# A change to a kernel

A Trainium2 kernel in raw Bass. Each change is traced through the code before it is run; then its result is given, and at the end why.

## The inputs

From the reference program:

~~~python
kernel_name = 'mk_adaln_ffn_d1_seqx_r2_5ca7ce'
_drawn_inputs = setup_inputs
def setup_inputs(seed: int=0):
    np.random.seed(seed)
    _w = jnp.asarray
    def _rec_inputs():
        import jax
        import jax.numpy as jnp
        _rk = jax.random.key(seed)
        x = -7.109e-05 + 0.9999 * jax.random.normal(jax.random.fold_in(_rk, 1), (32, 128, 2048), jnp.float32)
        _lenS = 128 - jax.random.randint(jax.random.fold_in(_rk, 7), (32,), 0, max(1, 128 // 4) + 1, jnp.int32)
        _lenS2 = 128 - jax.random.randint(jax.random.fold_in(_rk, 8), (32,), 0, max(1, 128 // 4) + 1, jnp.int32)
        itok_B_0_30 = jax.random.randint(jax.random.fold_in(_rk, 11), (32,), 0, 31, jnp.int32)
        return (x, itok_B_0_30)
    x, itok_B_0_30 = _rec_inputs()
    def _L0_cond_setup():
        import jax, jax.numpy as jnp
        import numpy as np
        B, C, D, T, S = (64, 128, 128, 2048, 32)
        key = jax.random.key(seed)
        k1, k2, k3 = jax.random.split(key, 3)
        x = jax.random.normal(k1, (B, C, T), dtype=jnp.float32)
        subjects = jax.random.randint(k2, (B,), 0, S, dtype=jnp.int64)
        weights = jax.random.normal(k3, (S, C, D), dtype=jnp.float32) * (1.0 / np.sqrt(C))
        return {'x': x, 'subjects': subjects, 'weights': weights}
    _L0_cond_all = _L0_cond_setup()
    _L0_cond_in = {k: v for k, v in _L0_cond_all.items() if k in ('weights',)}
    del _L0_cond_all
    def _L0_ffn_setup():
        import jax, jax.numpy as jnp
        import numpy as np
        BATCH, TOK, DIM, OUT = (4, 1024, 2048, 2048)
        E, R, TOP_K = (8, 16, 2)
        SCALING = 16.0 / R
        key = jax.random.key(seed)
        ks = jax.random.split(key, 6)
        return {'x': jax.random.normal(ks[0], (BATCH, TOK, DIM), dtype=jnp.float32), 'W_base': jax.random.normal(ks[1], (OUT, DIM), dtype=jnp.float32) / np.sqrt(DIM), 'b_base': jax.random.normal(ks[2], (OUT,), dtype=jnp.float32) * 0.01, 'W_gate': jax.random.normal(ks[3], (E, DIM), dtype=jnp.float32) * 0.01, 'A': jax.random.normal(ks[4], (E, R, DIM), dtype=jnp.float32) / np.sqrt(DIM), 'B': jax.random.normal(ks[5], (OUT, OUT // OUT * R * 0 + R), dtype=jnp.float32)[None].repeat(E, 0) * 0.0 + jax.random.normal(ks[5], (E, OUT, R), dtype=jnp.float32) * 0.02}
    _L0_ffn_all = _L0_ffn_setup()
    _L0_ffn_in = {k: v for k, v in _L0_ffn_all.items() if k in ('W_base', 'b_base', 'W_gate', 'A', 'B')}
    del _L0_ffn_all
    return {'x': x, 'itok_B_0_30': itok_B_0_30, 'L0_cond_weights': _L0_cond_in['weights'], 'L0_ffn_W_base': _L0_ffn_in['W_base'], 'L0_ffn_b_base': _L0_ffn_in['b_base'], 'L0_ffn_W_gate': _L0_ffn_in['W_gate'], 'L0_ffn_A': _L0_ffn_in['A'], 'L0_ffn_B': _L0_ffn_in['B']}
def setup_inputs(seed=0):
    import zlib
    import numpy as np
    out = dict(_drawn_inputs(seed))
    spreads = {}
    factors = {'L0_ffn_b_base': 8.0}
    for name, (base, spread) in spreads.items():
        noise = np.random.default_rng([zlib.crc32(name.encode()), seed]).standard_normal(out[name].shape)
        drawn = base * np.exp(spread * noise) if base else spread * noise
        out[name] = jnp.asarray(drawn.astype(out[name].dtype))
    for name, factor in factors.items():
        out[name] = (out[name] * factor).astype(out[name].dtype)
    return out
~~~

## The kernel

This version passes the check below. Parts that the changes do not touch are left out, as marked.

~~~python
from contextlib import ExitStack
import concourse.bass as bass
from concourse import mybir
P = 128
NB = 32
T = 2048
O = 2048
NP = NB // 2
KH = T // 2
C4 = 4
Q = C4 * P
NSTEP = 2 * NP
E, R = 8, 16
ER = E * R
HW = ER + E
NU = 8
# ... lines 17 to 32 left out
AX_X = mybir.AxisListType.X
NPROD = 7
A11, S1, A12, S2, A22, S4, S3 = range(NPROD)
B11, T1, B21, T2, T4, B22, T3 = range(NPROD)
U_A11, U_S1, U_A12, U_A22 = range(4)
SLOTS = 9
WHOLE = 3
NXR = 6
def adaln_ffn_kernel(nc, x, idx, w_cond, w_base, b_base, w_gate, a_lora, b_lora, out):
    part_dram = nc.dram_tensor("part_scratch", [NB, P, O], F32, kind="Internal").ap()
    h_dram = nc.dram_tensor("h_scratch", [NP, P, 2 * HW], F32, kind="Internal").ap()
    ft_dram = nc.dram_tensor("ft_scratch", [P, 3 * 2 * C4 * HW], F16, kind="Internal").ap()
    bt_dram = nc.dram_tensor("bt_scratch", [P, 2 * O], F16, kind="Internal").ap()
    wt_dram = nc.dram_tensor("wt_scratch", [NPROD, 2, P, 2, C4, Q], F16, kind="Internal").ap()
    inv_dram = nc.dram_tensor("inv_scratch", [P, O], BF16, kind="Internal").ap()
    with ExitStack() as ctx:
        def sb(name, shape, dt=F32):
            return ctx.enter_context(nc.sbuf_tensor(name, shape, dt))
        def bank(name):
            return ctx.enter_context(nc.psum_tensor(name, [P, Q], F32))
        def sem(name):
            return ctx.enter_context(nc.semaphore(name))
        TT = sb("TT", [P, NPROD, 2, 2, C4, Q], F16)
        FT = sb("FT", [P, 3, 2, C4 * HW], F16)
        BT = sb("BT", [P, 2, O], F16)
# ... lines 58 to 63 stand in the diff
        AF = sb("a_full", [P, 4, Q])
        SO = sb("s_parts", [P, SLOTS, 2, C4, P], F16)
        XR = sb("x_res", [P, NXR, Q])
        PC = sb("p_copies", [P, 3, Q])
        TM = sb("t_sums", [P, 2, Q])
# ... lines 69 to 75 left out
        pieces = late_words[:, 0:1344].bitcast(F16).rearrange("p (i q n) -> p i q n", i=NPIECE, q=NPROD)
# ... lines 77 to 93 left out
        y_inv = sb("y_inv", [P, 2, 2])
# ... lines 95 to 123 left out
        BX = [bank("bank_x0"), bank("bank_x1")]
        BY = [bank("bank_y0"), bank("bank_y1")]
        BZ = bank("bank_z")
        BD = bank("bank_d")
        BC = bank("bank_c")
        BH = bank("bank_h")
        def bank_of(g, i):
            if g == NU // 2:
                return (BX[1], BD)[i % 2]
            if g > NU // 2:
                return (BX[1], BD, BZ, BY[0])[i]
            return (BX[0], BX[1], BY[0], BY[1])[i]
# ... lines 136 to 189 left out
        xr_in = [sem(f"xr{i}_in") for i in range(NXR)]
        xr_out = [sem(f"xr{i}_out") for i in range(NXR)]
# ... lines 192 to 206 left out
        t_in = [[sem(f"t{i}_{q}_in") for q in range(NPROD)] for i in range(2)]
# ... lines 208 to 212 left out
        dve_chain = sem("dve_chain")
# ... lines 214 to 220 left out
        xp_lo = sem("xp_lo")
# ... lines 222 to 226 left out
        prod_done = sem("prod_done")
        p_copied = sem("p_copied")
        t_done = sem("t_done")
        r_ready = sem("r_ready")
        r_added = sem("r_added")
# ... lines 232 to 241 left out
        d_added = sem("d_added")
        last_added = sem("last_added")
# ... lines 244 to 275 left out
        def pair(n):
            return n % NP, n // NP
        def quads(t):
            return t.rearrange("p (c n) -> p c n", c=C4)
        def t_dst(q, u, part):
            s, r = u // 4, u % 4
# ... lines 282 to 295 stand in the diff
            return C4 * g + c + 1
        def piece(g, c, part):
            return (2 * (C4 * g + c) + part) % NPIECE
        def piece_turn(g, c, part):
            return 16 * ((2 * (C4 * g + c) + part) // NPIECE + 1)
        def xr_slot(m):
# ... lines 302 to 309 stand in the diff
        block = ctx.enter_context(nc.Block())
        @block.sync
        def _(sp):
            def load_x(n):
                p, k = pair(n)
                sp.dma_start(X[:, :, :], x[2 * p:2 * p + 2, :, k * KH:(k + 1) * KH].rearrange("b p t -> p b t")
# ... lines 316 to 321 left out
            def load_rows(g):
                k, u = g // NU, g % NU
                s, r = u // 4, u % 4
                for i in range(2):
                    o = s * KH + i * Q + r * P
                    at = (2 * g + i) % 4 + 4 * (g // (NU // 2))
                    sp.dma_start(rows_of(g, i), w_base[o:o + P, k * KH:(k + 1) * KH]).then_inc(stage_in[at], 16)
            def load_rows_ahead(g, chunks):
                s, r = g // 4, g % 4
                for i in range(2):
                    o = s * KH + i * Q + r * P
# ... lines 333 to 337 left out
            def store_piece(g, c, part):
                s, r = g // 4, g % 4
                sp.wait_ge((bg_hi, bg_lo)[part], n_chunk(g, c))
                at = piece(g, c, part)
                sp.dma_start(wt_dram[:, s, :, part, c, r * P:(r + 1) * P].rearrange("q p n -> p q n"), pieces[:, at, :, :]
                             ).then_inc(bg_out[at], 16)
            def store_inv(g):
                s, r = g // 4, g % 4
                sp.wait_ge(bg_inv, g + 1)
                sp.dma_start(inv_dram[:, s * KH:(s + 1) * KH].rearrange("p (i n) -> p i n", i=2)[:, :, r * P:(r + 1) * P],
                             inv_piece.rearrange("p (i n) -> p i n", i=2)).then_inc(bg_inv_out, 16)
# ... lines 349 to 370 stand in the diff
            sp.wait_ge(idx_in, 16)
            load_x(0)
            sp.dma_start(b_staged.rearrange("p (e n) -> p e n", e=E), b_rows).then_inc(b_in, 16)
            load_rows(1)
# ... lines 375 to 379 left out
            sp.wait_ge(xp_lo, 2)
# ... lines 381 to 387 left out
            sp.wait_ge(s_lo, NPROD)
# ... lines 389 to 407 left out
            for m in range(3):
                sp.wait_ge(xr_out[xr_slot(m)], xr_turn(m))
                load_tile(m + NXR)
            sp.wait_ge(xp_lo, 4)
            load_x(2)
            for n in range(NSTEP):
                p, k = pair(n)
# ... lines 415 to 423 left out
                for j in range(4 if n == 0 else 0, 8):
# ... lines 425 to 428 left out
                    if n == NP - 1 and j == 0:
                        sp.wait_ge(bg_out[H0_PIECE], piece_turn(NU - 1, C4 - 2, 1))
# ... lines 431 to 437 left out
                    if j == 0:
# ... lines 439 to 441 left out
                        if n + 2 < NSTEP:
                            sp.wait_ge(xp_lo, 2 * (n + 2))
                            load_x(n + 2)
                        if k == 1 and n + 1 < NSTEP:
# ... lines 446 to 452 left out
                    if m > 0 and m - 1 + NXR < 8 * NSTEP:
                        last = m - 1
                        sp.wait_ge(xr_out[xr_slot(last)], xr_turn(last))
                        load_tile(last + NXR)
# ... lines 457 to 461 left out
                        load_inv(0)
                    if n == NP - 1 and j == 6:
                        sp.wait_ge(bt_out, 16)
                        sp.dma_start(BT[:, :, :].rearrange("p s o -> p (s o)"), bt_dram).then_inc(bt_in, 16)
# ... lines 466 to 472 stand in the diff
            def link(ins):
                links[0] += 1
                ins.then_inc(pool_chain, 1)
                pool.wait_ge(pool_chain, links[0])
# ... lines 477 to 483 left out
            def w_lower(g):
                u = g % NU
                for i, q in enumerate((T1, T3, T2, T4)):
                    pool.wait_ge(w_sum_hi, 4 * g + i + 1)
# ... lines 488 to 494 stand in the diff
                chunk = full[c % 2].rearrange("p (i n) -> p i n", i=8)
                pool.wait_ge(bg_copied, n_chunk(g, c))
                nc.gpsimd.tensor_tensor(chunk[:, 5, :], chunk[:, 2, :], chunk[:, 0, :], ALU.subtract)
                link(nc.gpsimd.tensor_tensor(chunk[:, 4, :], chunk[:, 0, :], chunk[:, 1, :], ALU.subtract))
                link(nc.gpsimd.tensor_tensor(chunk[:, 6, :], chunk[:, 2, :], chunk[:, 4, :], ALU.subtract))
                nc.gpsimd.tensor_tensor(chunk[:, 7, :], chunk[:, 6, :], chunk[:, 3, :], ALU.subtract).then_inc(bg_sum, 1)
            def split_f_lo(k, dst):
                pool.wait_ge(f_hi, k + 1)
                nc.gpsimd.tensor_tensor(dst[:, 0:2, 1, :].rearrange("p f (c n) -> p f c n", n=HW),
                                        F12[k].rearrange("p (f c) n -> p f c n", f=2),
                                        dst[:, 0:2, 0, :].rearrange("p f (c n) -> p f c n", n=HW), ALU.subtract)
                nc.gpsimd.tensor_tensor(dst[:, 2, 1, :].rearrange("p (c n) -> p c n", n=HW), F21[k],
                                        dst[:, 2, 0, :].rearrange("p (c n) -> p c n", n=HW),
                                        ALU.subtract).then_inc(f_lo, 1)
            def add_r(m):
                n, j = m // 8, m % 8
                if n >= NP:
                    if j >= 4:
                        pool.wait_ge(d_added, 8 * (n - NP) + j + 1)
                    else:
                        pool.wait_ge(xr_in[xr_slot(m)], xr_turn(m))
                pool.wait_ge(r_ready, m + 1)
                nc.gpsimd.tensor_tensor(XR[:, xr_slot(m), :], XR[:, xr_slot(m), :], TM[:, m % 2, :],
                                        ALU.add).then_inc(r_added, 1)
            pool.wait_ge(b_in, 16)
            for k in range(4):
                part = nc.gpsimd.tensor_copy(
                    b_columns[:, k * Q:(k + 1) * Q].rearrange("p (j e r) -> p e j r", j=NJ // 4, e=E),
                    b_staged.rearrange("p (e j r) -> p e j r", e=E, j=NJ)[:, :, k * (NJ // 4):(k + 1) * (NJ // 4), :])
            part.then_inc(b_reordered, 1)
# ... lines 525 to 528 left out
            for k in range(2):
                ins = nc.gpsimd.tensor_tensor(F21[k], F12[k][:, C4:2 * C4, :], F12[k][:, 0:C4, :], ALU.subtract)
# ... lines 531 to 546 left out
            for n in range(NSTEP):
# ... lines 548 to 559 left out
                else:
                    for j in range(8 if n < NSTEP - 1 else 7):
                        add_r(8 * n + j)
        @block.scalar
        def _(act):
            def split_x_hi(n, i):
# ... lines 566 to 574 left out
                nc.scalar.activation(XP[:, 0, i, :], X[:, i, :], ACT.Copy, scale=xw_scale[:, i:i + 1])
                nc.scalar.activation(WCP[:, 0, i, :], WC[:, i, :], ACT.Copy,
                                     scale=xw_scale[:, 2 + i:3 + i]).then_inc(xp_hi, 1)
            def copy_a(n, u):
                act.wait_ge(cond_done, 4 * n + u + 1)
                if n > 0 and u == 0:
                    act.wait_ge(s_lo, NPROD * n)
# ... lines 582 to 586 left out
                nc.scalar.activation(AF[:, u, :], BC[:, :], ACT.Copy, scale=Y_DOWN).then_inc(af_copied, 1)
            af_of = {A11: 0, S1: 1, A12: 2, S2: 0, A22: 3, S4: 2, S3: 1}
            def s_upper(n, q):
                m = NPROD * n + q
                if n == 1 and q == S1:
                    act.wait_ge(w_sum_lo, 4 * (NU - 1) + 1)
                if m >= SLOTS:
                    before = m - SLOTS
                    act.wait_ge(prod_done, n_prod(before // NPROD, 1, before % NPROD))
                if q == S2:
                    act.wait_ge(s_sums, 3 * n + 1)
                elif q == S4:
                    act.wait_ge(s_sums, 3 * n + 2)
                elif q == S3:
# ... lines 601 to 603 left out
                nc.scalar.activation(SO[:, slot(n, q), 0, :, :], quads(AF[:, af_of[q], :]), ACT.Copy).then_inc(s_hi, 1)
            def copy_p(n, s, i):
                par = n % 2
                src, q, at, row = ((BX[s], 0, 0, 0), (BY[1], 1, 1, 1), (BX[s], 3, 0, 0), (BZ, 4, 2, 1))[i]
                act.wait_ge(prod_done, n_prod(n, s, q))
# ... lines 609 to 621 stand in the diff
                for i in range(2):
                    at = (2 * g + i) % 4 + 4 * (g // (NU // 2))
                    act.wait_ge(stage_in[at], 16 * (g % (NU // 2) // 2 + 1))
                    junk_at = ((B22, B11) if g >= NU // 2 else (B11, T1))[i]
                    ins = nc.scalar.activation(TT[:, junk_at, u // 4, :, :, u % 4 * P:(u % 4 + 1) * P],
                                               rows_of(g, i).rearrange("p (a c n) -> p a c n", a=2, c=C4), ACT.Abs,
                                               accum_out=row_sum[:, g % 2, i:i + 1])
                ins.then_inc(w_sums, 1)
            def w_upper_first(g):
# ... lines 631 to 633 left out
                nc.scalar.copy(inv_w[:, s * KH:(s + 1) * KH].rearrange("p (i n) -> p i n", i=2)[:, :, r * P:(r + 1) * P],
# ... lines 635 to 638 left out
                nc.scalar.activation(c12_of(g), bank_of(g, 0)[:, :], ACT.Copy).then_inc(w_first, 1)
                upper(g, 1, B11)
            def upper(g, i, q):
                act.wait_ge(w_tr, 4 * g + i + 1)
                nc.scalar.activation(t_dst(q, g % NU, 0), quads(bank_of(g, i)[:, :]), ACT.Copy).then_inc(w_first, 1)
            def w_upper_rest(g):
                upper(g, 2, B22)
                upper(g, 3, B21)
                for i, q in enumerate((T1, T3, T2, T4)):
                    act.wait_ge(w_sum, 4 * g + i + 1)
                    if g == NU // 2:
                        if q in (T1, T3):
                            act.wait_ge(f_lo, i + 1)
                        elif q == T2:
# ... lines 653 to 655 left out
                    nc.scalar.activation(t_dst(q, g % NU, 0), quads(t_full(g, q)), ACT.Copy).then_inc(w_sum_hi, 1)
# ... lines 657 to 659 left out
            def sum_rows_ahead(g):
                if g == 0:
                    act.wait_ge(w_sum_lo, 4 * NU)
                if g > 0:
                    for part in range(2):
                        act.wait_ge(bg_out[piece(g - 1, C4 - 1, part)], piece_turn(g - 1, C4 - 1, part))
                    act.wait_ge(bg_out[piece(g - 1, C4 - 2, 1)], piece_turn(g - 1, C4 - 2, 1))
# ... lines 667 to 671 left out
            def scale_rows_ahead(g, chunks):
                act.wait_ge(bg_scaled, g + 1)
                for i in range(2):
                    act.wait_ge(bg_rows[i], 16 * n_window(g, chunks[0]))
                    rows = halves(xp_rows[:, i, :], chunks)
                    ins = nc.scalar.activation(rows, rows, ACT.Copy, scale=row_scale[:, i:i + 1])
# ... lines 678 to 683 left out
            def copy_chunk(g, c):
# ... lines 685 to 687 left out
                else:
                    act.wait_ge(s_lo, NPROD * (n_window(g, c) + 1))
                nc.scalar.activation(full[c % 2][:, 0:Q], BD[:, :], ACT.Copy).then_inc(bg_copied, 1)
            def upper_chunk(g, c):
# ... lines 692 to 696 left out
                at = piece(g, c, 0)
                if piece_turn(g, c, 0) > 16:
                    act.wait_ge(bg_out[at], piece_turn(g, c, 0) - 16)
                nc.scalar.activation(pieces[:, at, :, :], full[c % 2][:, P:8 * P].rearrange("p (q n) -> p q n", q=NPROD),
                                     ACT.Copy).then_inc(bg_hi, 1)
            def load_weights(s, q):
                act.wait_ge(prod_done, n_prod(NP - 1, s, q))
                if s == 1 and q == 0:
                    for part in range(2):
                        act.wait_ge(bg_out[piece(NU - 1, C4 - 1, part)], piece_turn(NU - 1, C4 - 1, part))
                    act.wait_ge(bg_out[piece(NU - 1, C4 - 2, 1)], piece_turn(NU - 1, C4 - 2, 1))
                act.dma_start(TT[:, q, s, :, :, :], wt_dram[SAVED.index(q), s, :, :, :, :]).then_inc(t_in[s][q], 16)
# ... lines 709 to 712 left out
            def split_f_hi(k, dst):
                nc.scalar.activation(dst[:, 0:2, 0, :].rearrange("p f (c n) -> p f c n", n=HW),
                                     F12[k].rearrange("p (f c) n -> p f c n", f=2), ACT.Copy)
                nc.scalar.activation(dst[:, 2, 0, :].rearrange("p (c n) -> p c n", n=HW), F21[k],
                                     ACT.Copy).then_inc(f_hi, 1)
            def copy_features(j):
                act.wait_ge(a_tr, j + 1)
                nc.scalar.activation(F12[j // 2][:, j % 2 * C4:(j % 2 + 1) * C4, 0:ER], quads(BZ[:, :]),
                                     ACT.Copy).then_inc(a_copied, 1)
# ... lines 722 to 752 left out
            for k in range(2):
                nc.scalar.activation(F12[k][:, :, ER:HW],
                                     BC[:, k * 8 * E:(k + 1) * 8 * E].rearrange("p (c n) -> p c n", c=8),
                                     ACT.Copy).then_inc(f_full, 1)
# ... lines 757 to 760 left out
            nc.scalar.activation(BT_first[:, 0:O], b_transposed, ACT.Copy, scale=b_scale[:, 0:1]).then_inc(b_hi, 1)
# ... lines 762 to 794 left out
            for n in range(1, NSTEP):
                more = n + 1 < NSTEP
# ... lines 797 to 826 left out
                if n >= NP:
                    act.wait_ge(hwT_filled, n - NP + 1)
                    nc.scalar.activation(hwT[:, 0, :], BD[:, 0:2 * P], ACT.Copy).then_inc(hwT_hi, 1)
# ... lines 830 to 858 left out
                else:
# ... lines 860 to 863 left out
                    if more:
# ... lines 865 to 867 left out
                    copy_p(n, 1, U2_COPY)
                    if more:
# ... lines 870 to 874 left out
                elif chunks:
                    scale_rows_ahead(g, chunks)
                copy_p(n, 1, P4_COPY)
# ... lines 878 to 883 left out
        def _(dve):
            links = [0]
            def link(ins):
                links[0] += 1
                ins.then_inc(dve_chain, 1)
                dve.wait_ge(dve_chain, links[0])
            def power_of_two(dst, src, clamp):
                link(nc.vector.tensor_scalar(clamp, src, TINY, None, ALU.max))
                link(nc.vector.tensor_scalar(dst.bitcast(U32), clamp.bitcast(U32), EXP_MASK, None, ALU.bitwise_and))
            def find_maxima(n):
# ... lines 894 to 896 left out
                nc.vector.tensor_reduce(amax[:, 0:2], X[:, :, :], AX_X, ALU.max, apply_absolute_value=True)
# ... lines 898 to 900 left out
            def find_top(n):
# ... lines 902 to 906 left out
                nc.vector.tensor_scalar(top_diag[:, :], ident[0:4, 0:4], top_pow2[:, :], None,
                                        ALU.mult).then_inc(amax_top_ready, 1)
            def scale_x(n):
# ... lines 910 to 912 left out
                nc.vector.tensor_scalar(xw_scale[:, :], rpow2[:, :], TOP_X, None, ALU.mult).then_inc(x_scaled, 1)
                nc.vector.tensor_tensor(X[:, 1, 0:Q], X[:, 1, 0:Q], X[:, 1, Q:KH], ALU.add).then_inc(xs_added, 1)
                link(nc.vector.scalar_tensor_tensor(out=y_inv[:, n % 2, :], in0=pow2[:, 0:2], scalar=Y_UNIT,
                                                    in1=pow2[:, 2:4], op0=ALU.mult, op1=ALU.mult))
            def split_x_lo(n, i):
                dve.wait_ge(xp_hi, 2 * n + i + 1)
                nc.vector.scalar_tensor_tensor(out=XP[:, 1, i, :], in0=X[:, i, :], scalar=xw_scale[:, i:i + 1],
                                               in1=XP[:, 0, i, :], op0=ALU.mult, op1=ALU.subtract)
                nc.vector.scalar_tensor_tensor(out=WCP[:, 1, i, :], in0=WC[:, i, :], scalar=xw_scale[:, 2 + i:3 + i],
                                               in1=WCP[:, 0, i, :], op0=ALU.mult, op1=ALU.subtract).then_inc(xp_lo, 1)
            af_of = {A11: 0, S1: 1, A12: 2, S2: 0, A22: 3, S4: 2, S3: 1}
            def s_lower(n, q):
                dve.wait_ge(s_hi, n_s(n, q))
                nc.vector.tensor_tensor(SO[:, slot(n, q), 1, :, :], quads(AF[:, af_of[q], :]), SO[:, slot(n, q), 0, :, :],
# ... lines 927 to 930 left out
            def sum_s4_s3(n):
                dve.wait_ge(s_sums, 3 * n + 1)
                dve.wait_ge(s_lo, n_s(n, A12))
                nc.vector.tensor_tensor(AF[:, 2, :], AF[:, 2, :], AF[:, 0, :], ALU.subtract).then_inc(s_sums, 1)
# ... lines 935 to 944 stand in the diff
                dve.wait_ge(p_copied, n_copy(n, s, copy))
                if m >= 2:
                    dve.wait_ge(r_added, m - 1)
                nc.vector.scalar_tensor_tensor(out=TM[:, m % 2, :], in0=src[:, :],
# ... lines 949 to 961 stand in the diff
                if 0 < n <= NP:
                    dve.wait_ge(h_out, 16 * n)
                for i in range(2):
                    ins = nc.vector.scalar_tensor_tensor(out=h[:, i, :], in0=BH[:, i * HW:(i + 1) * HW],
                                                         scalar=y_inv[:, n % 2, i:i + 1], in1=inv_ag[:, :],
                                                         op0=ALU.mult, op1=ALU.mult)
                if n < NP:
                    ins.then_inc(h_ready, 1)
                else:
                    link(ins)
                    dve.wait_ge(h_in, 16 * (n - NP + 1))
                    ins = nc.vector.tensor_tensor(h[:, :, :], h[:, :, :], h0[:, :, :], ALU.add)
# ... lines 974 to 977 left out
            def route_tokens(n):
# ... lines 979 to 982 left out
                link(nc.vector.scalar_tensor_tensor(out=found[:, :, :], in0=shifted[:, :, :], scalar=0.0,
                                                    in1=iota_m8[:, :, :], op0=ALU.is_equal, op1=ALU.mult))
                link(nc.vector.tensor_reduce(first[:, :, :], found[:, :, :], AX_X, ALU.min))
                link(nc.vector.tensor_tensor(pick1[:, :, :], iota_m8[:, :, :], wide(first), ALU.is_equal))
                link(nc.vector.scalar_tensor_tensor(out=rest[:, :, :], in0=pick1[:, :, :], scalar=-1e38,
                                                    in1=shifted[:, :, :], op0=ALU.mult, op1=ALU.add))
                link(nc.vector.tensor_reduce(rest_max[:, :, :], rest[:, :, :], AX_X, ALU.max))
                link(nc.vector.tensor_tensor(found[:, :, :], rest[:, :, :], wide(rest_max), ALU.is_equal))
                link(nc.vector.tensor_tensor(found[:, :, :], found[:, :, :], iota_m8[:, :, :], ALU.mult))
                link(nc.vector.tensor_reduce(first[:, :, :], found[:, :, :], AX_X, ALU.min))
                link(nc.vector.tensor_tensor(pick2[:, :, :], iota_m8[:, :, :], wide(first), ALU.is_equal))
                link(nc.vector.tensor_tensor(pick2[:, :, :], pick1[:, :, :], pick2[:, :, :], ALU.add))
                dve.wait_ge(exps_ready, n - NP + 1)
                link(nc.vector.tensor_reduce(exp_sum[:, :, :], exps[:, :, :], AX_X, ALU.add))
                link(nc.vector.reciprocal(rtop[:, :, :], exp_sum[:, :, :]))
                link(nc.vector.tensor_tensor(top_p[:, :, :], exps[:, :, :], wide(rtop), ALU.mult))
                link(nc.vector.tensor_tensor(top_p[:, :, :], top_p[:, :, :], pick2[:, :, :], ALU.mult))
                link(nc.vector.tensor_reduce(top_sum[:, :, :], top_p[:, :, :], AX_X, ALU.add))
                link(nc.vector.reciprocal(rtop[:, :, :], top_sum[:, :, :]))
                link(nc.vector.scalar_tensor_tensor(out=route[:, :, :], in0=top_p[:, :, :], scalar=SCALING,
                                                    in1=wide(rtop), op0=ALU.mult, op1=ALU.mult))
            def weigh_features(n):
                if n > NP:
                    dve.wait_ge(hwT_filled, n - NP)
                for i in range(2):
                    ins = nc.vector.tensor_tensor(
                        hw[:, i, :].rearrange("p (e r) -> p e r", e=E),
                        h[:, i, 0:ER].rearrange("p (e r) -> p e r", e=E),
                        route[:, i, :].rearrange("p (e a) -> p e a", a=1).to_broadcast([P, E, R]), ALU.mult)
                link(ins)
                link(nc.vector.tensor_tensor(hw[:, :, :], hw[:, :, :],
                                             inv_b[:, :].rearrange("p (a n) -> p a n", a=1).to_broadcast([P, 2, P]),
                                             ALU.mult))
# ... lines 1016 to 1018 left out
                if n > NP:
                    dve.wait_ge(d_added, 8 * (n - NP))
                link(nc.vector.tensor_scalar(hw_inv[:, :], hw_pow2[:, :, 0], 1.0 / TOP, None, ALU.mult))
                nc.vector.scalar_tensor_tensor(out=hw[:, :, :], in0=hw[:, :, :], scalar=TOP,
                                               in1=hw_rpow2[:, :, :].to_broadcast([P, 2, P]),
                                               op0=ALU.mult, op1=ALU.mult).then_inc(hw_ready, 1)
            def split_hwT_lo(n):
                dve.wait_ge(hwT_hi, n - NP + 1)
                nc.vector.scalar_tensor_tensor(out=hwT[:, 1, :], in0=BD[:, 0:2 * P], scalar=1.0, in1=hwT[:, 0, :],
                                               op0=ALU.mult, op1=ALU.subtract).then_inc(hwT_ready, 1)
            def add_delta(n, j):
                m = 8 * n + j
                dve.wait_ge(delta_done, 8 * (n - NP) + j + 1)
                if j < 4:
# ... lines 1033 to 1039 stand in the diff
            def w_scales(g):
                dve.wait_ge(w_sums, g + 1)
                power_of_two(row_pow2[:, :], row_sum[:, g % 2, :], row_clamped[:, :])
                link(nc.vector.reciprocal(row_rpow2[:, :], row_pow2[:, :]))
                if g > 1:
# ... lines 1045 to 1047 left out
                for i in range(2):
                    nc.vector.tensor_scalar(diag[g % 2][:, i, :], ident[:, :], row_rpow2[:, i:i + 1], TOP_W,
                                            ALU.mult, ALU.mult)
                    ins = nc.vector.tensor_scalar(diag_inv[:, i, :], ident[:, :], row_pow2[:, i:i + 1], 1.0 / TOP_W,
                                                  ALU.mult, ALU.mult)
                ins.then_inc(w_diag, 1)
            def lower(g, q, src):
                nc.vector.scalar_tensor_tensor(out=t_dst(q, g, 1), in0=quads(src[:, :]), scalar=1.0,
                                               in1=t_dst(q, g, 0), op0=ALU.mult, op1=ALU.subtract).then_inc(w_lo, 1)
# ... lines 1057 to 1083 left out
            def scales_ahead(g):
# ... lines 1085 to 1090 left out
                nc.vector.tensor_scalar(row_scale[:, :], row_rpow2[:, :], TOP_W, None, ALU.mult).then_inc(bg_scaled, 1)
                for i in range(2):
                    ins = nc.vector.tensor_scalar(diag_inv[:, i, :], ident[:, :], row_pow2[:, i:i + 1], 1.0 / TOP_W,
                                                  ALU.mult, ALU.mult)
# ... lines 1095 to 1103 left out
            def lower_chunk(g, c):
# ... lines 1105 to 1107 left out
                at = piece(g, c, 1)
                if piece_turn(g, c, 1) > 16:
                    dve.wait_ge(bg_out[at], piece_turn(g, c, 1) - 16)
                nc.vector.tensor_tensor(pieces[:, at, :, :], full[c % 2][:, P:8 * P].rearrange("p (q n) -> p q n", q=NPROD),
# ... lines 1112 to 1133 left out
            nc.vector.tensor_scalar(agb_diag_inv[:, 0:P], ident[:, :], agb_pow2[:, :], 1.0 / TOP_A,
                                    ALU.mult, ALU.mult).then_inc(agb_diag, 1)
            dve.wait_ge(agb_diag, 1)
            agb_scales(1, E)
            nc.vector.tensor_scalar(agb_diag_inv[0:E, P:P + E], ident[0:E, 0:E], agb_pow2[0:E, :], 1.0 / TOP_A,
                                    ALU.mult, ALU.mult).then_inc(agb_diag, 1)
            nc.vector.tensor_scalar(g_staged, g_staged, agb_rpow2[0:E, :], TOP_A,
                                    ALU.mult, ALU.mult).then_inc(g_scaled, 1)
# ... lines 1142 to 1154 left out
            nc.vector.tensor_scalar(agb_diag_inv[:, 0:P], ident[:, :], agb_pow2[:, :], 1.0 / TOP,
                                    ALU.mult, ALU.mult).then_inc(agb_diag, 1)
# ... lines 1157 to 1164 left out
            nc.vector.scalar_tensor_tensor(out=BT_first[:, O:2 * O], in0=b_transposed, scalar=b_scale[:, :],
                                           in1=BT_first[:, 0:O], op0=ALU.mult, op1=ALU.subtract).then_inc(b_lo, 1)
# ... lines 1167 to 1196 left out
            finish(0, 1, C12)
# ... lines 1198 to 1201 left out
            finish(0, 1, C21)
            finish(0, 1, C22)
            for n in range(1, NSTEP):
                more, second = n + 1 < NSTEP, n >= NP
# ... lines 1206 to 1213 left out
                if n > NP and more:
                    find_top(n + 1)
                if second:
# ... lines 1217 to 1220 left out
                finish(n, 0, C11)
                if more:
# ... lines 1223 to 1225 left out
                if second:
                    split_hwT_lo(n)
                if more:
# ... lines 1229 to 1234 left out
                finish(n, 0, C12)
                if whole:
                    lower_chunk(g, chunks[3])
                if second:
                    add_delta(n, 0)
                finish(n, 0, C21)
                finish(n, 0, C22)
                if second and more:
                    s_lower(n + 1, A11)
                if second:
                    add_delta(n, 1)
                if not second:
# ... lines 1247 to 1250 left out
                    finish(n, 1, C11)
# ... lines 1252 to 1255 left out
                    s_lower(n + 1, S3)
                else:
                    if more:
                        s_lower(n + 1, S1)
                        sum_s2(n + 1)
# ... lines 1261 to 1267 stand in the diff
                        sum_s4_s3(n + 1)
                        s_lower(n + 1, A22)
                    add_delta(n, 4)
                    if more:
                        s_lower(n + 1, S4)
# ... lines 1273 to 1276 left out
                if n + 2 < NSTEP:
                    find_maxima(n + 2)
                finish(n, 1, C12)
                if second:
                    add_delta(n, 6)
# ... lines 1282 to 1287 stand in the diff
                nc.tensor.matmul(dst, lhs[0], rhs[0], start=start, stop=False, skip_group_check=chained)
                nc.tensor.matmul(dst, lhs[0], rhs[1], start=False, stop=False, skip_group_check=chained)
                return nc.tensor.matmul(dst, lhs[1], rhs[0], start=False, stop=stop, skip_group_check=chained)
            def spread(g):
# ... lines 1292 to 1294 left out
                for i in range(2):
                    mm = nc.tensor.matmul(BH[:, i * P:(i + 1) * P], ones[:, :], diag_inv[:, i, :], start=True, stop=True)
                mm.then_inc(w_spread, 1)
            def w_quad(g, i):
# ... lines 1299 to 1306 left out
                elif g == late_unit and i == 1:
                    pe.wait_ge(agb_inv, 2)
                elif g == late_unit and i >= 2:
                    consumed(g, i - 2)
                elif g == late_unit + 1 and i < 2:
                    consumed(g - 1, i + 2)
                elif g == late_unit + 1 and i == 2:
                    pe.wait_ge(p_copied, n_copy(0, 0, P4_COPY))
                elif g == late_unit + 1 and i == 3:
                    pe.wait_ge(t_done, n_tile(0, 0, C11))
                block_of, half = ((1, 0), (0, 0), (1, 1), (0, 1))[i]
                rows = rows_of(g, block_of)
                for c in range(C4):
                    mm = nc.tensor.matmul(bank_of(g, i)[:, c * P:(c + 1) * P],
                                          rows[:, half * Q + c * P:half * Q + (c + 1) * P],
                                          diag[g % 2][:, block_of, :], start=True, stop=True)
                mm.then_inc(w_tr, 1)
# ... lines 1324 to 1327 left out
            def cond(n, u):
                i, half = ((0, 0), (1, 0), (0, 1), (1, 1))[u]
                pe.wait_ge(xp_lo, 2 * n + 1 + i)
                if n > 0 or u > 0:
                    pe.wait_ge(af_copied, 4 * n + u)
                for c in range(C4):
                    ts = slice(half * Q + c * P, half * Q + (c + 1) * P)
                    mm = three(BC[:, c * P:(c + 1) * P], [XP[:, s, i, ts] for s in range(2)],
                               [WCP[:, s, i, :] for s in range(2)], True, True)
                mm.then_inc(cond_done, 1)
            def product(n, s, q):
# ... lines 1339 to 1341 left out
                if n == 0:
# ... lines 1343 to 1345 left out
                    elif q == 1:
                        pe.wait_ge(w_lo, 3 * unit + 3)
                        pe.wait_ge(w_sum_lo, 4 * unit + 1)
                    elif q == 3:
                        pe.wait_ge(w_sum_lo, 4 * unit + 3)
                    elif q == 4:
# ... lines 1352 to 1354 left out
                if q == 0 and n > 0:
                    pe.wait_ge(t_done, n_tile(n - 1, s, C22))
                elif q == 1 and before >= 0:
                    pe.wait_ge(t_done, n_tile(before // 2, before % 2, C12))
                elif q == 2 and before >= 0:
                    pe.wait_ge(t_done, n_tile(before // 2, before % 2, C11))
                elif q == 3:
                    pe.wait_ge(p_copied, n_copy(n, s, P1_COPY))
                elif q == 4 and before >= 0:
                    pe.wait_ge(p_copied, n_copy(before // 2, before % 2, P4_COPY))
                elif q == 5:
                    pe.wait_ge(p_copied, n_copy(n, s, P5_COPY))
                elif q == 6:
# ... lines 1368 to 1373 stand in the diff
                               opens and c == 0, c == C4 - 1, q not in (2, 4))
                mm.then_inc(prod_done, 1)
            def cond_after(n):
                if n < NP:
                    return {(0, 5): U_A11, (0, 6): U_S1, (1, 0): U_A12, (1, 1): U_A22}
# ... lines 1379 to 1388 left out
            def make_features(n):
# ... lines 1390 to 1394 left out
                if n > NP:
                    pe.wait_ge(d_added, 8 * (n - NP))
                for i, terms in enumerate((((A11, 0), (A12, 1)), ((S1, 0), (A22, 2)))):
                    for t, (q, f) in enumerate(terms):
                        for c in range(C4):
                            mm = three(BH[:, i * HW:(i + 1) * HW], [SO[:, slot(n, q), part, c, :] for part in range(2)],
                                       [FT[:, f, part, c * HW:(c + 1) * HW] for part in range(2)],
                                       t == c == 0, t == 1 and c == C4 - 1)
                mm.then_inc(h_done, 1)
            def spread_ahead(g):
                pe.wait_ge(bg_diag, g + 1)
                for i in range(2):
                    mm = nc.tensor.matmul(BD[:, i * P:(i + 1) * P], ones[:, :], diag_inv[:, i, :], start=True, stop=True)
                mm.then_inc(bg_spread, 1)
            def turn_chunk(g, c):
# ... lines 1410 to 1414 left out
                for i, (block_of, half) in enumerate(((1, 0), (0, 0), (1, 1), (0, 1))):
                    mm = nc.tensor.transpose(BD[:, i * P:(i + 1) * P],
                                             xp_rows[:, block_of, half * Q + c * P:half * Q + (c + 1) * P], ident[:, :])
                mm.then_inc(bg_tr, 1)
            def transpose_hw(n):
                pe.wait_ge(hw_ready, n - NP + 1)
                if n > NP:
                    pe.wait_ge(d_added, 8 * (n - NP))
                for i in range(2):
# ... lines 1424 to 1430 stand in the diff
                        pe.wait_ge(bt_in, 16)
                elif j == 1:
                    pe.wait_ge(h_ready, n + 1)
                else:
                    pe.wait_ge(d_added, 8 * (n - NP) + j - 1)
                three((BD, BH)[j % 2][:, :], [hwT[:, part, i * P:(i + 1) * P] for part in range(2)],
                      [BT[:, part, o:o + Q] for part in range(2)], True, True).then_inc(delta_done, 1)
            pe.wait_ge(consts, E + 2)
            def transpose_a(j):
                if j > 0:
                    pe.wait_ge(a_copied, j)
                for c in range(C4):
                    ts = slice(j * Q + c * P, j * Q + (c + 1) * P)
                    mm = nc.tensor.matmul(BZ[:, c * P:(c + 1) * P], a_staged[:, ts], agb_diag_f, start=True, stop=True)
                mm.then_inc(a_tr, 1)
            def transpose_b(j):
# ... lines 1447 to 1450 left out
                for c in range(C4):
                    mm = nc.tensor.transpose(BD[:, c * P:(c + 1) * P],
                                             b_columns[:, (C4 * j + c) * P:(C4 * j + c + 1) * P], ident[:, :])
                mm.then_inc(b_tr, 1)
# ... lines 1455 to 1481 left out
            for c in range(16):
                mm = nc.tensor.transpose(BC[:, c * E:(c + 1) * E], g_staged[:, c * P:(c + 1) * P], ident[0:E, 0:E])
            mm.then_inc(g_tr, 1)
# ... lines 1485 to 1516 left out
            for q in range(NPROD):
# ... lines 1518 to 1521 left out
            for n in range(1, NSTEP):
                more, second = n + 1 < NSTEP, n >= NP
# ... lines 1524 to 1529 left out
                if more:
# ... lines 1531 to 1533 left out
                for q in range(1, NPROD):
# ... lines 1535 to 1537 left out
                    if q == 2 and more:
                        spread_maxima(n + 1)
                    if q == 4 and second:
                        transpose_hw(n)
                    if more and (0, q) in cond_after(n):
# ... lines 1543 to 1555 stand in the diff
_INS = ['x', 'itok_B_0_30', 'L0_cond_weights', 'L0_ffn_W_base', 'L0_ffn_b_base', 'L0_ffn_W_gate', 'L0_ffn_A',
        'L0_ffn_B']
_OUTS = [((NB, P, O), 'float32')]
def kernel(**inputs):
    import numpy as _np
# ... lines 1561 to 1569 left out
    for i, (shape, dtype) in enumerate(_OUTS):
# ... lines 1571 to 1576 left out
~~~

## The check

Each version is built for the chip and then run in the instruction-level simulator with its race detector on. The run must end, and the outputs must be finite and agree with the reference within bounds. A version can fail by a data race, a semaphore race, a deadlock, NaN or inf, wrong values, a read of memory that it has not written, or a refusal by the build. The simulator fills memory that was never written with NaN and refuses most reads of bytes that still belong to an earlier tile. The race detector takes semaphore waits and drains, with what follows from them, as order. Queue order serves between TensorE's matmuls and transposes, except in the row-tile case below; on another engine it does not order a compute instruction's write after an earlier compute instruction's read, whatever the distance. It also counts as data races, when nothing orders them, two engines on one PSUM bank and 32-partition quadrant, reads included; two matmuls from different row tiles of one tiling mode into one bank and quadrant; and two Pool instructions in which different Q7 cores both read or both write the same 16 partitions, the cores being counted from each operand's start partition. A wait on an engine's compute instruction covers its earlier compute instructions. Most reads of SBUF or PSUM bytes last written under another tensor's name are refused, padding included.

## Change 1, to the kernel above

~~~diff
--- before.py
+++ after.py
@@ -58,6 +58,7 @@
         bias = BT[:, :, :].rearrange("p s o -> p (s o)").bitcast(F32)
         inv_w = sb("inv_w", [P, O], BF16)
         X = sb("x", [P, 2, KH])
+        last_p1 = X[:, 0, 0:Q]
         XP = sb("x_parts", [P, 2, 2, KH], F16)
         WC = sb("w_cond", [P, 2, P])
         WCP = sb("w_cond_parts", [P, 2, 2, P], F16)
@@ -282,14 +283,19 @@
             return TT[:, q, s, part, :, r * P:(r + 1) * P]
         def slot(n, q):
             return (NPROD * n + q) % SLOTS
+        LAST_PRODUCTS = (0, 1, 3, 4, 5, 6, 2)
+        LAST_TILES = (1, 2, 3, 0)
+        def is_last(n, s):
+            return n == NSTEP - 1 and s == 1
         def n_prod(n, s, q):
-            return 2 * NPROD * n + NPROD * s + q + 1
+            at = LAST_PRODUCTS.index(q) if is_last(n, s) else q
+            return 2 * NPROD * n + NPROD * s + at + 1
         P1_COPY, P5_COPY, U2_COPY, P4_COPY = range(4)
         def n_copy(n, s, i):
             return 4 * (2 * n + s) + i + 1
         C11, C12, C21, C22 = range(4)
         def n_tile(n, s, c):
-            return 4 * (2 * n + s) + c + 1
+            return 4 * (2 * n + s) + (LAST_TILES.index(c) if is_last(n, s) else c) + 1
         def n_s(n, q):
             return NPROD * n + q + 1
         def n_chunk(g, c):
@@ -302,8 +308,10 @@
             return m % NXR
         def xr_turn(m):
             return 16 * (m // NXR + 1)
-        def tile_of(j):
-            s, c = j // 4, j % 4
+        def tile_of(m):
+            s, c = m % 8 // 4, m % 4
+            if is_last(m // 8, s):
+                c = LAST_TILES[c]
             return c // 2, s * KH + (c % 2) * Q
         H0_PIECE = piece(NU - 1, C4 - 2, 1)
         assert H0_PIECE == 1
@@ -349,22 +357,26 @@
             def load_inv(s):
                 sp.dma_start(inv_w[:, s * KH:(s + 1) * KH], inv_dram[:, s * KH:(s + 1) * KH]).then_inc(inv_in[s], 16)
             def load_tile(m):
-                n, j = m // 8, m % 8
-                p, k = pair(n)
-                i, o = tile_of(j)
+                p, k = pair(m // 8)
+                i, o = tile_of(m)
                 src = x if k == 0 else part_dram
                 sp.dma_start(XR[:, xr_slot(m), :], src[2 * p + i, :, o:o + Q]).then_inc(xr_in[xr_slot(m)], 16)
             def store_tile(m):
                 n, j = m // 8, m % 8
                 p, k = pair(n)
-                i, o = tile_of(j)
+                i, o = tile_of(m)
                 if k == 1 and j < 4:
                     sp.wait_ge(d_added, 8 * (n - NP) + j + 1)
                 elif m < 8 * NSTEP - 1:
                     sp.wait_ge(r_added, m + 1)
-                else:
-                    sp.wait_ge(last_added, 1)
                 dst = part_dram if k == 0 else out
+                if m == 8 * NSTEP - 1:
+                    for half in range(2):
+                        cols = slice(half * (Q // 2), (half + 1) * (Q // 2))
+                        sp.wait_ge(last_added, half + 1)
+                        sp.dma_start(out[2 * p + i, :, o + cols.start:o + cols.stop], XR[:, xr_slot(m), cols]
+                                     ).then_inc(xr_out[xr_slot(m)], 16)
+                    return
                 sp.dma_start(dst[2 * p + i, :, o:o + Q], XR[:, xr_slot(m), :]).then_inc(xr_out[xr_slot(m)], 16)
             sp.dma_start(idx_sb[:, :], idx.rearrange("(a b) -> a b", a=1)).then_inc(idx_in, 16)
             load_rows(0)
@@ -466,7 +478,7 @@
                 if n == NP - 1:
                     load_inv(1)
             for i in range(NXR):
-                sp.wait_ge(xr_out[i], 16 * ((8 * NSTEP - 1 - i) // NXR + 1))
+                sp.wait_ge(xr_out[i], 16 * ((8 * NSTEP - 1 - i) // NXR + 1 + ((8 * NSTEP - 1) % NXR == i)))
         @block.gpsimd
         def _(pool):
             links = [0]
@@ -488,7 +500,7 @@
                     nc.gpsimd.tensor_tensor(t_dst(q, u, 1), quads(t_full(g, q)), t_dst(q, u, 0),
                                             ALU.subtract).then_inc(w_sum_lo, 1)
             def add_bias(m):
-                _, o = tile_of(m % 8)
+                _, o = tile_of(m)
                 pool.wait_ge(xr_in[xr_slot(m)], xr_turn(m))
                 link(nc.gpsimd.tensor_tensor(XR[:, xr_slot(m), :], XR[:, xr_slot(m), :], bias[:, o:o + Q], ALU.add))
             def add_up(g, c):
@@ -609,13 +621,17 @@
                 before = 2 * n + s - 1
                 if i == P1_COPY and before >= 0:
                     act.wait_ge(t_done, n_tile(before // 2, before % 2, C12))
-                elif i == U2_COPY:
+                elif i == U2_COPY and not is_last(n, s):
                     act.wait_ge(t_done, n_tile(n, s, C11))
                 elif i == P5_COPY and before >= 0:
                     act.wait_ge(t_done, n_tile(before // 2, before % 2, C22))
                 elif i == P4_COPY and before >= 0:
                     act.wait_ge(t_done, n_tile(before // 2, before % 2, C21))
-                nc.scalar.activation(PC[:, at, :], src[:, :], ACT.Copy,
+                dst = PC[:, at, :]
+                if i == P1_COPY and is_last(n, s):
+                    act.wait_ge(xp_lo, 2 * NSTEP)
+                    dst = last_p1
+                nc.scalar.activation(dst, src[:, :], ACT.Copy,
                                      scale=y_inv[:, par, row:row + 1]).then_inc(p_copied, 1)
             def sum_rows(g):
                 k, u = g // NU, g % NU
@@ -935,10 +951,10 @@
                 dve.wait_ge(af_copied, 4 * n + U_A22 + 1)
                 nc.vector.tensor_tensor(AF[:, 1, :], AF[:, 3, :], AF[:, 0, :], ALU.subtract).then_inc(s_sums, 1)
             def finish(n, s, c):
-                m = 8 * n + 4 * s + c
+                m = n_tile(n, s, c) - 1
                 src, at, q, copy, op = ((BY[0], 0, 2, P1_COPY, ALU.add), (BY[1], 0, 5, U2_COPY, ALU.add),
                                         (BX[s], 2, 6, P4_COPY, ALU.subtract), (BX[s], 1, 6, P5_COPY, ALU.add))[c]
-                _, o = tile_of(m % 8)
+                _, o = tile_of(m)
                 dve.wait_ge(prod_done, n_prod(n, s, q))
                 if n == NP and c == C11:
                     dve.wait_ge(inv_in[s], 16)
@@ -949,13 +965,23 @@
                                                scalar=y_inv[:, n % 2, c // 2:c // 2 + 1],
                                                in1=PC[:, at, :], op0=ALU.mult, op1=op).then_inc(t_done, 1)
                 dve.wait_ge(t_done, m + 1)
-                if m < 8 * NSTEP - 1:
-                    nc.vector.tensor_tensor(TM[:, m % 2, :], TM[:, m % 2, :], inv_w[:, o:o + Q],
-                                            ALU.mult).then_inc(r_ready, 1)
-                else:
-                    link(nc.vector.tensor_tensor(TM[:, m % 2, :], TM[:, m % 2, :], inv_w[:, o:o + Q], ALU.mult))
-                    dve.wait_ge(d_added, 8 * NP)
-                    nc.vector.tensor_tensor(XR[:, xr_slot(m), :], XR[:, xr_slot(m), :], TM[:, m % 2, :],
+                nc.vector.tensor_tensor(TM[:, m % 2, :], TM[:, m % 2, :], inv_w[:, o:o + Q],
+                                        ALU.mult).then_inc(r_ready, 1)
+            def finish_last():
+                m = 8 * NSTEP - 1
+                n = NSTEP - 1
+                _, o = tile_of(m)
+                dve.wait_ge(p_copied, n_copy(n, 1, P1_COPY))
+                dve.wait_ge(r_added, m - 1)
+                dve.wait_ge(d_added, 8 * NP)
+                for half in range(2):
+                    cols = slice(half * (Q // 2), (half + 1) * (Q // 2))
+                    tm = TM[:, m % 2, cols]
+                    dve.wait_ge(prod_done, n_prod(n, 1, 2) + half)
+                    link(nc.vector.scalar_tensor_tensor(out=tm, in0=BY[0][:, cols], scalar=y_inv[:, n % 2, 0:1],
+                                                        in1=last_p1[:, cols], op0=ALU.mult, op1=ALU.add))
+                    link(nc.vector.tensor_tensor(tm, tm, inv_w[:, o + cols.start:o + cols.stop], ALU.mult))
+                    nc.vector.tensor_tensor(XR[:, xr_slot(m), cols], XR[:, xr_slot(m), cols], tm,
                                             ALU.add).then_inc(last_added, 1)
             def features(n):
                 dve.wait_ge(h_done, n + 1)
@@ -1033,7 +1059,7 @@
                     dve.wait_ge(r_added, m + 1)
                 else:
                     dve.wait_ge(xr_in[xr_slot(m)], xr_turn(m))
-                i, _ = tile_of(j)
+                i, _ = tile_of(m)
                 nc.vector.scalar_tensor_tensor(out=XR[:, xr_slot(m), :], in0=(BD, BH)[j % 2][:, :],
                                                scalar=hw_inv[:, i:i + 1], in1=XR[:, xr_slot(m), :],
                                                op0=ALU.mult, op1=ALU.add).then_inc(d_added, 1)
@@ -1261,7 +1287,7 @@
                     add_delta(n, 2)
                     if more:
                         s_lower(n + 1, A12)
-                    finish(n, 1, C11)
+                        finish(n, 1, C11)
                     add_delta(n, 3)
                     if more:
                         s_lower(n + 1, S2)
@@ -1282,6 +1308,7 @@
                     add_delta(n, 7)
                 finish(n, 1, C21)
                 finish(n, 1, C22)
+            finish_last()
         @block.tensor
         def _(pe):
             def three(dst, lhs, rhs, start, stop, chained=False):
@@ -1368,6 +1395,14 @@
                     pe.wait_ge(p_copied, n_copy(n, s, U2_COPY))
                 dst = (BX[s], BY[1], BY[0], BX[s], BZ, BY[1], BX[s])[q]
                 opens = q in (0, 1, 2, 4)
+                if is_last(n, s) and q == 2:
+                    for half in range(2):
+                        cols = slice(half * (Q // 2), (half + 1) * (Q // 2))
+                        for c in range(C4):
+                            mm = three(dst[:, cols], [SO[:, slot(n, q), part, c, :] for part in range(2)],
+                                       [TT[:, q, s, part, c, cols] for part in range(2)], c == 0, c == C4 - 1)
+                        mm.then_inc(prod_done, 1)
+                    return
                 for c in range(C4):
                     mm = three(dst[:, :], [SO[:, slot(n, q), part, c, :] for part in range(2)],
                                [TT[:, q, s, part, c, :] for part in range(2)],
@@ -1424,7 +1459,7 @@
                     mm = nc.tensor.transpose(BD[:, i * P:(i + 1) * P], hw[:, i, :], ident[:, :])
                 mm.then_inc(hwT_filled, 1)
             def delta(n, j):
-                i, o = tile_of(j)
+                i, o = tile_of(8 * n + j)
                 if j == 0:
                     pe.wait_ge(hwT_ready, n - NP + 1)
                     if n == NP:
@@ -1543,13 +1578,13 @@
                         cond(n + 1, cond_after(n)[0, q])
                     if q == 6 and second:
                         delta(n, 0)
-                for q in range(NPROD):
+                for at, q in enumerate(range(NPROD) if more else LAST_PRODUCTS):
                     product(n, 1, q)
                     if more and (1, q) in cond_after(n):
                         cond(n + 1, cond_after(n)[1, q])
-                    if second and q < 6:
-                        delta(n, q + 1)
-                        if q == 5:
+                    if second and at < 6:
+                        delta(n, at + 1)
+                        if at == 5:
                             delta(n, 7)
                 if ahead_chunks and ahead_chunks[0] == 0:
                     spread_ahead(ahead)
~~~

### Trace

**Step 1. Hunks in order.**
- `last_p1` names `X[:, 0, 0:Q]`.
- `LAST_PRODUCTS`, `LAST_TILES` and `is_last` renumber `n_prod` and `n_tile` for n = 31, s = 1.
- `tile_of` takes the global tile number m. `load_tile`, `store_tile`, `add_bias`, `add_delta` and `delta` follow it.
- `store_tile(255)` becomes two half stores on `last_added` 1 and 2, both incrementing `xr_out[3]`; the final SP wait counts one more.
- `copy_p`: the last U2 copy drops its C11 wait. The last P1 copy waits `xp_lo` and writes `last_p1`.
- `finish` loses its special last tile. `finish_last` works on halves of `BY[0]`, `TM`, `XR` and `last_p1`.
- The DVE loop skips `finish(31, 1, C11)` and ends with `finish_last()`.
- `product(31, 1, 2)` is split into two column halves of `BY[0]`, each incrementing `prod_done`.
- The PE loop uses `LAST_PRODUCTS` on the last trip.

**Step 2. Numbering of products.** For (31, 1) the base is 14·31 + 7 = 441. Products 0, 1, 3, 4, 5, 6 end at `prod_done` 442 to 447, and product 2 gives 448 and 449. `n_prod(31, 1, 2)` is 441 + 6 + 1 = 448, so `finish_last` waits for 448, then 449. The copies wait 442 (P1), 443 (P5), 444 (U2) and 445 (P4). For an ordinary step such as (5, 0) nothing changes. The counts agree.

**Step 3. Numbering of tiles.** (31, 1) covers m = 252 to 255. `LAST_TILES.index` puts C12 at 252, C21 at 253, C22 at 254, C11 at 255. `finish(31, 1, C12)` gets m = 253 − 1 = 252; `tile_of(252)` turns c = 0 into 1, giving i = 0 and o = KH + Q, the C12 columns. `load_tile(252)` reads those same columns of `part_dram`, and `delta(31, 4)` uses the same i and o. `t_done` stands at 252 before this tile, so the wait for m + 1 = 253 is met by its own increment. Tiles, loads and stores match.

**Step 4. Does U2 overwrite `PC[:, 0]` while someone still reads it?** Its C11 wait is gone, but P1 no longer uses `PC[:, 0]` here. The earlier reader is `finish(31, 0, C12)`, and the P1 call still executes `act.wait_ge(t_done, n_tile(before // 2, before % 2, C12))` with before = 62, that is 250. P1 comes before U2 on this engine by the `n_copy` numbering. That wait covers U2.

**Step 5. Is `last_p1` free when written?** The readers of `X[:, 0, 0:Q]` for step 31 are `split_x_hi` and `split_x_lo`. `xp_lo` reaches 64 only after both DVE splits, and each of those waits on `xp_hi`. `act.wait_ge(xp_lo, 2 * NSTEP)` is 64. No `load_x` past 31 is issued, because of `if n + 2 < NSTEP`. The bytes are read back after `p_copied` reaches the P1 count. Other aliases of X are in left-out lines.

**Step 6. Can anything wait for ever?** Product 3 waits for P1, which needs only 442 and `xp_lo` 64. Product 5 waits for P5, product 6 for U2 (444, from product 3). Product 2 waits `t_done` of (31, 0, C11), which is 249, long met. `finish(31, 1, C12)` needs product 5 at 446, and `add_delta` 6 and 7 need `delta(n, 6)` and `delta(n, 7)`, issued after product 6 at `at == 5`. Pool runs `add_r` up to 254, and its `r_ready` 255 comes from `finish` of C22. `finish_last` waits `r_added` 254, from `add_r(253)`. SP's last wait on slot 3 is 16·(42 + 1 + 1) = 704: 43 ordinary turns, with the last tile's second half as one more. No cycle appears in the printed lines.

**Step 7. `finish_last` operands.** `TM[:, 1, cols]` was last read by `add_r(253)`, covered by `r_added` 254. `XR` slot 3 was last written by `add_delta(31, 7)`, covered by `dve.wait_ge(d_added, 8 * NP)` = 128. Each half's chain goes through `link`. There is one PSUM input and an SBUF second input, which is legal.

**Step 8. The split product 2.** The code is `mm = three(dst[:, cols], ..., c == 0, c == C4 - 1)` with `dst` = `BY[0]`. Does the second half's `start` damage the first half's sum? The Trainium skill's PSUM page says such a start clears the written-bits of the whole bank but leaves data, and the first half is already complete. The values survive.

**Step 9. Is the first half read while the second is being written?** `BY[0]` is `bank("bank_y0")`, `[P, Q]` F32: 512·4 = 2048 bytes, one whole bank on all four quadrants. PE's half 0 issues 4·3 = 12 matmuls into columns 0:256 and increments `prod_done` to 448. PE then goes straight on, with no wait, to 12 more matmuls into columns 256:512 of that same bank. DVE meets `dve.wait_ge(prod_done, n_prod(n, 1, 2) + half)` at 448 and runs `scalar_tensor_tensor(... in0=BY[0][:, cols] ...)` on columns 0:256.

Does another wait in `finish_last` hold DVE until 449? P1's copy, `r_added` 254 and `d_added` 128 all depend on work issued before product 2: `delta(31, 7)` is issued at `at == 5`, product 2 at `at == 6`. None follows the second half. Does PE wait for DVE between halves? The loop body holds only matmuls and the increment.

So a DVE read and PE writes share bank and quadrants unordered. The PSUM page of the Trainium skill says disjoint columns of one bank still collide, and that guarding must go by bank × quadrant; the check counts this as a data race. The former code waited for the whole product before reading `BY[0]`.

**Step 10. Remaining places.** The second DVE read waits 449 and has no later writer. The half stores wait `last_added` 1 and 2, each set by the add into its own `XR` half, so the store of half 0 touches other bytes than DVE's work on half 1.

**Step 11. Weighing.** Renumbering, buffer reuse and counts hold in the printed lines. The lone fault is the DVE read of half of `BY[0]` while PE writes the other half of the bank, with no semaphore between. It depends on no seed, and the race detector should report it as a PSUM bank conflict near the end of the run.

Verdict before the run: it fails with a data race (chance of passing: 4 in 100).

### Result

The version failed with a data race.

~~~text
PsumBankConflict: PSUM bank conflict (core 0): DVE READ(bank_y0) and the earlier PE WRITE(bank_y0) both use PSUM bank 2, partitions 0-31, and nothing orders them: the earlier instruction is PE instruction #9279 and engine DVE is only synchronized with PE instructions through #9267.
Prior Instruction I-22110 :  PE Matmult out=[dt.float32@bank_y0_set+256:[[512, 128], [1, 256]]] in=[dt.float16@TT_set+22272:[[57344, 128], [1, 256]], dt.float16@s_parts_set+3968:[[9216, 128], [1, 128]]] start_tensor_calc=False stop_tensor_calc=True tile_size=(128, 128) tile_position=(0, 0)  update:S[prod_done]++1
Current Instruction I-11406 : DVE TensorScalarPtr wait:S[prod_done]>=448 out=[dt.float32@t_sums_set+512:[[1024, 128], [1, 256]]] in=[dt.float32@bank_y0_set:[[512, 128], [1, 256]], dt.float32@y_inv_set+2:[[4, 128], [1, 1]], dt.float32@x_set:[[2048, 128], [1, 256]]] op0=AluOpType.mult reverse0=False op1=AluOpType.add reverse1=False apply_transpose=False is_tensor_scalar_addr=False is_scalar_tensor_tensor=True is_tensor_tensor_scan=False negate_second_output=False  update:S[dve_chain]++1
~~~

## Trying a fix

Step 9 found this. The DVE read waits `prod_done` 448 and is ordered through PE #9267; conflicting PE write #9279, twelve matmuls later, targets `bank_y0` at +256. Half 1 needs another bank: `BX[0]` is free once `finish(31, 0, C22)` brings `t_done` to 252.

~~~diff
--- before.py
+++ after.py
@@ -979,5 +979,5 @@
                     tm = TM[:, m % 2, cols]
                     dve.wait_ge(prod_done, n_prod(n, 1, 2) + half)
-                    link(nc.vector.scalar_tensor_tensor(out=tm, in0=BY[0][:, cols], scalar=y_inv[:, n % 2, 0:1],
+                    link(nc.vector.scalar_tensor_tensor(out=tm, in0=(BY[0], BX[0])[half][:, cols], scalar=y_inv[:, n % 2, 0:1],
                                                         in1=last_p1[:, cols], op0=ALU.mult, op1=ALU.add))
                     link(nc.vector.tensor_tensor(tm, tm, inv_w[:, o + cols.start:o + cols.stop], ALU.mult))
@@ -1399,6 +1399,8 @@
                     for half in range(2):
                         cols = slice(half * (Q // 2), (half + 1) * (Q // 2))
+                        if half == 1:
+                            pe.wait_ge(t_done, n_tile(n, 0, C22))
                         for c in range(C4):
-                            mm = three(dst[:, cols], [SO[:, slot(n, q), part, c, :] for part in range(2)],
+                            mm = three((dst, BX[0])[half][:, cols], [SO[:, slot(n, q), part, c, :] for part in range(2)],
                                        [TT[:, q, s, part, c, cols] for part in range(2)], c == 0, c == C4 - 1)
                         mm.then_inc(prod_done, 1)
~~~

DVE reads half 0 from `BY[0]` while PE writes half 1 into `BX[0]`, so the banks differ. The wait for 252 covers the last DVE reads of `BX[0]`, and through them the ScalarE copies; it needs only products of s = 0, so no cycle appears. Counts and PSUM allocation stay the same. The remaining risk is a left-out late user of `BX[0]`, or a fault in the half stores that the run never reached. Chance of passing: 91 in 100.

The patched version passed the check.

The pass confirms that separate banks for the halves satisfy the detector; the patched version was not run on a chip. The patch cures the fault and keeps the early read of the first half; the second is still read only at `prod_done` 449. The forecast's "it needs only products of s = 0" is false: `add_delta(n, 0)` precedes that finish, so `delta(31, 0)` is needed too. The new wait adds no order: `delta(31, 7)` already waited for `d_added` 126. No printed place shows the same slip.

## Why change 1 failed

The deciding rule is that two engines must be ordered per PSUM bank and quadrant, reads included; it stands in the check and in the Trainium skill's PSUM page. Before the change, one wait for the whole product protected these lines. A chip is exposed too: by that page such an overlap in time raises `PSUM_COLLISION`, and the reader mostly gets wrong data (not run).

The trace in hindsight. Step 9 decided it and holds. Two sentences, in steps 5 and 6, are false as written. Step 5's list of readers leaves out `find_maxima`, whose `tensor_reduce` reads all of `X[:, :, :]`; it is earlier DVE work feeding the scales that `split_x_lo` uses, so the wait for `xp_lo` 64 covers it. Step 6 says P1 needs only 442 and `xp_lo` 64, but P1 also waits for `t_done` 250, as step 4 states; that count comes from the (31, 0) tiles and closes no cycle. The recount holds: products 442 to 449, tiles 252 to 255, `t_done` 249 and 250, `d_added` 128, and 16·44 = 704 for `xr_out[3]`. Step 5 left aliases of `X` open because lines are omitted; the patched version keeps `last_p1`, so the check does not object to it. The same pass fits the renumbering and the no-cycle finding of steps 2, 3 and 6.

To carry over. When a PSUM result is split into column halves so that a reader can start early, check whether both halves share a bank and quadrant: a semaphore per half orders only that half, while the other half's matmuls can still collide with the read.
